# A change to a kernel

A Trainium2 kernel in raw Bass. Each change is traced through the code before it is run; then its result is given, and at the end why.

## The inputs

From the reference program:

~~~python
kernel_name = 'mk_seq_preln_d1_jaxref_r8_45c972'
~~~

The reference program's inputs, by name, type and shape:

~~~text
L0_attn_x: float32 [32, 256, 128]
L0_attn_Wq: float32 [4, 128, 128]
L0_attn_bq: float32 [4, 128]
L0_attn_Wk: float32 [4, 128, 128]
L0_attn_bk: float32 [4, 128]
L0_attn_Wv: float32 [4, 128, 128]
L0_attn_bv: float32 [4, 128]
L0_attn_Wo: float32 [4, 128, 128]
L0_attn_bo: float32 [4, 128]
L0_attn_u_bias: float32 [4, 16, 8]
L0_attn_W1: float32 [4, 512, 128]
L0_attn_b1: float32 [4, 512]
L0_attn_W2: float32 [4, 128, 512]
L0_attn_b2: float32 [4, 128]
L0_attn_ln1_w: float32 [4, 128]
L0_attn_ln1_b: float32 [4, 128]
L0_attn_ln2_w: float32 [4, 128]
L0_attn_ln2_b: float32 [4, 128]
L0_ffn_router_w: float32 [16, 128]
L0_ffn_correction_bias: float32 [16]
L0_ffn_gate_w: float32 [16, 128, 32]
L0_ffn_up_w: float32 [16, 128, 32]
L0_ffn_down_w: float32 [16, 32, 128]
L0_ffn_shared_gate_w: float32 [256, 128]
L0_ffn_shared_up_w: float32 [256, 128]
L0_ffn_shared_down_w: float32 [128, 256]
~~~

## The kernel

This version passes the check below. Parts that the changes do not touch are left out, as marked.

~~~python
from contextlib import ExitStack
import numpy as np
import concourse.bass as bass
from concourse import mybir
F32 = mybir.dt.float32
F32R = mybir.dt.float32r
BF16 = mybir.dt.bfloat16
ALU = mybir.AluOpType
ACT = mybir.ActivationFunctionType
AX_X = mybir.AxisListType.X
B, S, D = 32, 256, 128
H, HD = 16, 8
LAYERS, DI = 4, 512
T = S // 128
N = LAYERS * B
FC = DI // 128
SCALE = HD ** -0.5
PARTS_Q = (0, 0, 1)
PARTS_K = (0, 1, 0)
NP = len(PARTS_Q)
ROWS = 64
TILES = 128 // ROWS
PLACES = H // TILES
LANE = ROWS // HD
MROW = ROWS - 2
RING = 4
ROUNDS = 6
PR = 5
VR = 3
HW = 16
VW = 3 * HW
MASK = -1.0e30
STACK_DMAS = 3 * NP
PER = 4
LAG = 6
X_PARTS = 4
E, G, EH = 16, 4, 32
HS = 256
NT = B * T
GU = E * EH + HS
HIGH, LOW = 3.0e38, -3.0e38
def wait_alone(eng, sem, value, apart):
    if not isinstance(value, int):
        eng.wait_ge(sem, value)
        eng.sem_inc(apart, 1)
    elif value > 0:
        eng.wait_ge(sem, value)
def at_least(eng, sem, value):
    if not isinstance(value, int) or value > 0:
        eng.wait_ge(sem, value)
def capped(value, most):
    return min(value, most) if isinstance(value, int) else value
def f32r_parts(x):
    parts = []
    for _ in range(2):
        bits = x.astype(np.float32).view(np.uint32).astype(np.uint64)
        bits = (bits + 0x7FF + ((bits >> 12) & 1)) & 0xFFFFF000
        p = bits.astype(np.uint32).view(np.float32)
        parts.append(p)
        x = x - p.astype(np.float64)
    return parts
def product_of_parts(pe, out, w, x):
    pe.matmul(out, w[0], x[0], start=True, stop=False)
    pe.matmul(out, w[1], x[0], start=False, stop=False)
    return pe.matmul(out, w[0], x[1], start=False, stop=True)
def position_tables():
    inv = (1.0 / np.float32(10000.0) ** (np.arange(0, HD, 2, dtype=np.float32) / np.float32(HD))).astype(np.float64)
    angle = np.arange(S, dtype=np.float64)[:, None] * inv[None, :]
    sin, cos = np.sin(angle), np.cos(angle)
    per = (slice(None), slice(None), None, slice(None))
    whole = (TILES, HD, PLACES, S)
    s8, c8 = np.concatenate([sin, sin], axis=1).T, np.concatenate([cos, -cos], axis=1).T
    turn = np.stack([np.broadcast_to(s8[None][per], whole).reshape(128, S),
                     np.broadcast_to(c8[None][per], whole).reshape(128, S)], axis=1).astype(np.float32)
    parts = f32r_parts(np.ascontiguousarray(np.concatenate([cos, sin], axis=1).T))
    keys = np.zeros((TILES, HD, LANE, S), np.float32)
    for c, p in enumerate(PARTS_K):
        keys[:, :, NP + c] = parts[p]
    keys[:, HD - 1, LANE - 2:] = -1
    keys = keys.reshape(128, S)
    q, k = np.arange(128)[:, None], np.arange(128)[None, :]
    mask = np.where(k > q, np.float32(MASK), np.float32(0))
    def by_tile(m):
        return np.tile(m.reshape(128 // ROWS, ROWS, 128).transpose(1, 0, 2), (TILES, 1, 1))
    eye = np.eye(128, dtype=np.float32)
    halves = np.stack([by_tile(eye), by_tile(mask), by_tile(mask.T)], axis=1)
    return {"c_turn": turn.reshape(128, -1), "c_keys": keys, "c_eye": eye, "c_halves": halves.reshape(128, -1)}
def layers_program(nc, a, h_all):
    with ExitStack() as ctx:
        def sb(name, shape, dt=F32):
            return ctx.enter_context(nc.sbuf_tensor(name, shape, dt))
        def sem(name):
            return ctx.enter_context(nc.semaphore(name))
        bank = ctx.enter_context(nc.psum_tensor("bank", [128, 8, 512], F32))
        w_qkv = sb("w_qkv", [128, LAYERS, 4 * D])
        w_now = sb("w_now", [128, 2, 2, 3 * D], F32R)
        w_o = sb("w_o", [128, LAYERS, D])
        w_1 = sb("w_1", [128, DI])
        w_1_parts = sb("w_1_parts", [128, 2, DI], F32R)
        w_2 = sb("w_2", [128, LAYERS, FC, D])
        b_v = sb("b_v", [128, LAYERS, D])
        b_o = sb("b_o", [128, LAYERS, D])
        b_2 = sb("b_2", [128, LAYERS, D])
        ln_cols = sb("ln_cols", [128, LAYERS, 4])
        b_cols = sb("b_cols", [128, LAYERS, 4])
        u_cols = sb("u_cols", [128, LAYERS, 2])
        b_1 = sb("b_1", [128, LAYERS, FC])
        turn = sb("turn", [128, 2, S])
        eye_t = sb("eye_t", [128, 128])
        eye = eye_t[:]
        eye_half = sb("eye_half", [128, 2, 128], BF16)
        mask_half = sb("mask_half", [128, 2, 4, 128], BF16)
# ... lines 113 to 121 left out
        rstd1 = sb("rstd1", [128, T])
        xn1 = sb("xn1", [128, T, D])
        xn1T = sb("xn1T", [128, S])
        xn1T_parts = sb("xn1T_parts", [128, 2, S], F32R)
        turn_s = sb("turn_s", [128, S])
        turn_c = sb("turn_c", [128, S])
        rotated = sb("rotated", [128, S])
        base = sb("base", [128, 2, 3, S], F32R)
        v_tok = sb("v_tok", [128, VR, T, D])
        v_pad = sb("v_pad", [128, 2, T, H // 2, VW])
        qstack = sb("qstack", [128, RING, PLACES, S], F32R)
        kstack = sb("kstack", [128, RING, PLACES, S], F32R)
        rowmax = sb("rowmax", [128, T, TILES, PLACES])
# ... lines 135 to 157 left out
        consts_cast = sem("consts_cast")
# ... lines 159 to 175 left out
        xn1T_ready = sem("xn1T_ready")
        qkv_done = sem("qkv_done")
        weights_high = sem("weights_high")
        weights_now = sem("weights_now")
        xn1_high = sem("xn1_high")
        xn1_low = sem("xn1_low")
        v_ready = sem("v_ready")
        turn_steps = sem("turn_steps")
        rot_ready = sem("rot_ready")
        qk_first = sem("qk_first")
        qk_rest = sem("qk_rest")
        rot_first = sem("rot_first")
        rot_rest = sem("rot_rest")
        stack_landed = [sem(f"stack_landed{i}") for i in range(RING)]
        vpad_ready = sem("vpad_ready")
# ... lines 191 to 224 left out
        CONST_DMAS = 11
        SLOTS = range(-2, N + LAG)
        def layer(n):
            return n // B
        def live(n):
            return 0 <= n < N
        def place(half, j, c):
            return c % TILES, (2 * half + j) * 2 + c // TILES
        block = ctx.enter_context(nc.Block())
        @block.sync
        def _(sp):
# ... lines 236 to 238 left out
            for c in range(X_PARTS):
                w = B // X_PARTS
                sp.dma_start(h_all[:, c * w:(c + 1) * w], x_tiles[:, c * w:(c + 1) * w]).then_inc(x_landed[c], 16)
            sp.dma_start(w_qkv[:], a["w_qkv"].rearrange("l p n -> p l n")).then_inc(consts_landed, 16)
            sp.dma_start(ln_cols[:], a["ln_cols"].rearrange("p (l c) -> p l c", l=LAYERS)).then_inc(consts_landed, 16)
            sp.dma_start(b_cols[:], a["b_cols"].rearrange("p (l c) -> p l c", l=LAYERS)).then_inc(consts_landed, 16)
            sp.dma_start(u_cols[:], a["u_cols"].rearrange("p (l c) -> p l c", l=LAYERS)).then_inc(consts_landed, 16)
            sp.dma_start(b_v[:], a["b_v"].rearrange("(o l) n -> o l n", o=1).broadcast_to([128, LAYERS, D])).then_inc(consts_landed, 16)
            sp.dma_start(turn[:], a["c_turn"].rearrange("p (a n) -> p a n", a=2)).then_inc(consts_landed, 16)
            sp.dma_start(b_o[:], a["bo"].rearrange("(o l) n -> o l n", o=1).broadcast_to([128, LAYERS, D])).then_inc(consts_landed, 16)
            sp.dma_start(b_2[:], a["b2"].rearrange("(o l) n -> o l n", o=1).broadcast_to([128, LAYERS, D])).then_inc(consts_landed, 16)
            sp.dma_start(w_o[:], a["w_o"].rearrange("l p n -> p l n")).then_inc(consts_landed, 16)
            sp.dma_start(b_1[:], a["b_1"].rearrange("p (l c) -> p l c", l=LAYERS)).then_inc(consts_landed, 16)
            sp.dma_start(w_2[:], a["w_2"].rearrange("l (c p) n -> p l c n", p=128)).then_inc(consts_landed, 16)
            sp.dma_start(w_1[:], a["w_1"][0]).then_inc(w1_landed, 16)
            sp.wait_ge(stack_cleared, 1)
            sp.wait_ge(keys_placed, RING)
            def content(n):
                r = n % RING
                sp.wait_ge(qk_rest, n + 1)
                at_least(sp, scoresT_done, ROUNDS * (n - 3))
                for c in range(NP):
                    sp.dma_start(qstack[c:128:LANE, r].bitcast(F32), base[:, PARTS_Q[c], 0].bitcast(F32)
                                 ).then_inc(stack_landed[r], 16)
                    sp.dma_start(kstack[c:128:LANE, r].bitcast(F32), base[:, PARTS_K[c], 1].bitcast(F32)
                                 ).then_inc(stack_landed[r], 16)
                sp.wait_ge(rot_rest, n + 1)
                for c in range(NP):
                    sp.dma_start(qstack[NP + c:128:LANE, r].bitcast(F32), base[:, PARTS_Q[c], 2].bitcast(F32)
                                 ).then_inc(stack_landed[r], 16)
            def maxima(n):
                r = n % RING
                sp.wait_ge(maxrows_ready, n + 1)
                for i in range(2):
                    sp.dma_start(qstack[MROW + i:128:ROWS, r].bitcast(F32), maxrows[i * H:(i + 1) * H, :].bitcast(F32)
                                 ).then_inc(maxrows_landed, 16)
            for s in SLOTS:
                if live(s):
                    content(s)
                if live(s - 2):
                    maxima(s - 2)
                if s > 0 and s % B == B // 2 and layer(s) + 1 < LAYERS:
                    sp.wait_ge(w1_split, 2 * (layer(s) + 1))
                    sp.dma_start(w_1[:], a["w_1"][layer(s) + 1]).then_inc(w1_landed, 16)
        @block.tensor
        def _(pe):
            def f1(n):
                pe.wait_ge(xn1_ready, 2 * (n + 1))
                at_least(pe, qk_rest, n)
                for t in range(T):
                    last = pe.transpose(bank[:, 5, t * 128:(t + 1) * 128], xn1[:, t], eye)
                last.then_inc(xn1_turned, 1)
            def f2(n, half):
                b, p = 5 + half, layer(n) % 2
                x = [xn1T_parts[:, p] for p in range(2)]
                def w(i):
                    return [w_now[:, p, part, i * D:(i + 1) * D] for part in range(2)]
                if half == 0:
                    pe.wait_ge(xn1_low, n + 1)
                    pe.wait_ge(weights_now, layer(n) + 1)
                    product_of_parts(pe, bank[:, b, 0:S], w(0), x)
                    product_of_parts(pe, bank[:, b, S:2 * S], w(1), x).then_inc(qkv_done, 1)
                else:
                    at_least(pe, v_ready, n)
                    at_least(pe, h2_ready, n - 6)
                    product_of_parts(pe, bank[:, b, 0:S], w(2), x)
                    for t in range(T):
                        last = pe.matmul(bank[:, b, S + t * D:S + (t + 1) * D], xn1T[:, t * 128:(t + 1) * 128],
                                         w_qkv[:, layer(n), 3 * D:4 * D], start=True, stop=True)
                    last.then_inc(qkv_done, 1)
            def m_round(n, k):
                r = n % RING
                if k == 0:
                    pe.wait_ge(stack_landed[r], 16 * STACK_DMAS * (n // RING + 1))
                    at_least(pe, maxrows_ready, n)
                at_least(pe, max_done, ROUNDS * n + k)
                t, heads = (0, 4) if k < 2 else (1, 2)
                p0, wide = heads * (k - 2 * t), 512 // heads
                for half in range(2):
                    for b in range(TILES):
                        rows = slice(b * ROWS, (b + 1) * ROWS)
                        v = bank[:, b, :].rearrange("p (h k) -> p h k", h=heads)
                        pe.matmul(v[:, :, t * 128 + half * 64:wide], eye_half[rows, half],
                                  mask_half[rows, half, 0:heads, half * 64:128],
                                  start=(half == 0), stop=True, skip_group_check=True)
                for i in range(heads):
                    for b in range(TILES):
                        rows = slice(b * ROWS, b * ROWS + MROW)
                        last = pe.matmul(bank[:, b, i * wide:(i + 1) * wide],
                                         qstack[rows, r, p0 + i, t * 128:(t + 1) * 128],
                                         kstack[rows, r, p0 + i, 0:wide], start=False, stop=True,
                                         skip_group_check=True)
                last.then_inc(scores_done, 1)
            def m1(n):
                pe.wait_ge(max_split, 2 * (n + 1))
                for t in range(T):
                    last = pe.transpose(bank[0:2 * H, 0, t * 128:(t + 1) * 128],
                                        maxparts[:, t].rearrange("p a h -> p (a h)").bitcast(F32), eye)
                last.then_inc(max_turned, 1)
# ... lines 338 to 383 left out
            def b1(n):
                pe.wait_ge(context_out, n + 1)
                at_least(pe, xn2T_ready, n)
                for t in range(T):
                    for half in range(2):
                        c = t * S + half * 128
                        last = pe.transpose(bank[:, 7, c:c + 128], ctxT_raw[:, half, t * 128:(t + 1) * 128], eye)
                last.then_inc(context_turned, 1)
            def b2(n):
                pe.wait_ge(ctx_ready, n + 1)
                for t in range(T):
                    last = pe.transpose(bank[:, 7, t * 128:(t + 1) * 128], ctx_tok[:, t * D:(t + 1) * D], eye)
                last.then_inc(ctx_turned, 1)
            def b3(n):
                pe.wait_ge(ctxT_ready, n + 1)
                for t in range(T):
                    last = pe.matmul(bank[:, 7, t * 128:(t + 1) * 128], ctxT[:, t * 128:(t + 1) * 128],
                                     w_o[:, layer(n)], start=True, stop=True)
                last.then_inc(proj_done, 1)
            def b4(n):
                pe.wait_ge(xn2_ready, 2 * (n + 1))
                for t in range(T):
                    last = pe.transpose(bank[:, 7, t * 128:(t + 1) * 128], xn2[:, t], eye)
                last.then_inc(xn2_turned, 1)
            def up(n):
                pe.wait_ge(xn2_low, n + 1)
                pe.wait_ge(w1_split, 2 * (layer(n) + 1))
                pe.wait_ge(exp_done, min(ROUNDS * (n + 2) + 5, ROUNDS * N))
                for c in range(FC):
                    last = product_of_parts(pe, bank[:, 2 + c // 2, (c % 2) * S:(c % 2 + 1) * S],
                                            [w_1_parts[:, p, c * 128:(c + 1) * 128] for p in range(2)],
                                            [xn2T_parts[:, p] for p in range(2)])
                    if c % 2 == 1:
                        last.then_inc(up_done, 1)
            def down(n, t):
                if t == 0:
                    pe.wait_ge(gelu_done, FC * (n + 1))
                    pe.wait_ge(v_ready, min(n + 7, N))
                    at_least(pe, h2_ready, n)
                for c in range(FC):
                    last = pe.matmul(bank[:, 6, t * 128:(t + 1) * 128], hidden[:, c, t * 128:(t + 1) * 128],
                                     w_2[:, layer(n), c], start=(c == 0), stop=(c == FC - 1))
                if t == T - 1:
                    last.then_inc(down_done, 1)
            pe.wait_ge(consts_landed, 16 * CONST_DMAS)
            pe.wait_ge(squares_landed, 48)
            pe.wait_ge(consts_cast, 4)
            pe.wait_ge(prefilled, 2)
            for s in SLOTS:
# ... lines 433 to 466 left out
        def _(act):
            def exp_round(n, k):
                act.wait_ge(scoresT_done, ROUNDS * n + k + 1)
                g = ROUNDS * n + k - PR
                if g >= 0:
                    act.wait_ge(context_done, g // 3 + 1)
                act.activation(probs[:, (ROUNDS * n + k) % PR], bank[:, 2:4, :], ACT.Exp, scale=SCALE
                               ).then_inc(exp_done, 1)
            def xn1T_out(n):
                scale, bias = ln_cols[:, layer(n), 0:1], ln_cols[:, layer(n), 1:2]
                act.wait_ge(xn1_turned, n + 1)
                at_least(act, qkv_done, 2 * n)
                act.activation(xn1T[:], bank[:, 5, 0:S], ACT.Identity, scale=scale, bias=bias).then_inc(xn1T_ready, 1)
            def xn2T_out(n):
                scale, bias = ln_cols[:, layer(n), 2:3], ln_cols[:, layer(n), 3:4]
                act.wait_ge(xn2_turned, n + 1)
                at_least(act, up_done, 2 * n)
                act.activation(xn2T[:], bank[:, 7, 0:S], ACT.Identity, scale=scale, bias=bias).then_inc(xn2T_ready, 1)
            def split_first(n):
                act.wait_ge(qkv_done, 2 * n + 1)
                if n > 0:
                    act.wait_ge(stack_landed[(n - 1) % RING], 16 * STACK_DMAS * ((n - 1) // RING + 1))
                for src in range(2):
                    last = act.activation(base[:, 0, src], bank[:, 5, src * S:(src + 1) * S], ACT.Identity,
                                          bias=b_cols[:, layer(n), src:src + 1])
                last.then_inc(qk_first, 1)
            def context_copy(n):
                act.wait_ge(context_done, 2 * (n + 1))
                at_least(act, context_turned, n)
                act.copy(ctxT_raw[:].rearrange("p g c -> p (g c)"), bank[:, 4, :]).then_inc(context_out, 1)
            def ctxT_out(n):
                act.wait_ge(ctx_turned, n + 1)
                at_least(act, proj_done, n)
                act.copy(ctxT[:], bank[:, 7, 0:S]).then_inc(ctxT_ready, 1)
            def load_table(count, function):
                at_least(act, tables_loaded, count)
                act.activation(table_probe[:], expo[:, 0:1], function).then_inc(tables_loaded, 1)
            def gelu(n):
                for c in range(FC):
                    act.wait_ge(up_done, 2 * n + c // 2 + 1)
                    if c == 0:
                        at_least(act, down_done, n)
                    act.activation(hidden[:, c], bank[:, 2 + c // 2, (c % 2) * S:(c % 2 + 1) * S], ACT.Gelu,
                                   bias=b_1[:, layer(n), c:c + 1]).then_inc(gelu_done, 1)
            act.wait_ge(squares_landed, 48)
            for r in range(RING):
                act.copy(kstack[:, r], keys_f.unsqueeze(1).broadcast_to([128, PLACES, S])).then_inc(keys_placed, 1)
            act.wait_ge(keys_placed, RING)
            act.wait_ge(consts_landed, 16 * CONST_DMAS)
            act.wait_ge(consts_cast, 4)
            act.wait_ge(prefilled, 2)
            for s in SLOTS:
# ... lines 519 to 538 left out
        def _(dve):
            dve.memset(expo[:], -0.5).then_inc(prefilled, 1)
            dve.wait_ge(squares_landed, 48)
            dve.tensor_copy(eye_half[:], halves_f[:, 0]).then_inc(consts_cast, 1)
            for tile, i in ((mask_half, 1), (maskT_half, 2)):
                dve.tensor_copy(tile[:], halves_f[:, i].unsqueeze(2).broadcast_to([128, 2, 4, 128])
                                ).then_inc(consts_cast, 1)
            rounds = B // PER // X_PARTS
            for part in range(X_PARTS):
# ... lines 548 to 562 left out
            def norm_stats(stats, mv, stats_sem, mv_sem, n):
                for t in range(T):
                    last = dve.bn_stats(stats[:, t], h_all[:, n % B, t])
                last.then_inc(stats_sem, 1)
                dve.wait_ge(stats_sem, n + 1)
                for t in range(T):
                    last = dve.bn_aggr(mv[:, t], stats[:, t])
                last.then_inc(mv_sem, 1)
            def norm_apply(xn, mv, rstd, rstd_sem, used_sem, xn_sem, n):
                dve.wait_ge(rstd_sem, n + 1)
                at_least(dve, used_sem, n)
                for t in range(T):
                    dve.tensor_scalar(xn[:, t], h_all[:, n % B, t], mv[:, t, 0:1], rstd[:, t:t + 1],
                                      ALU.subtract, ALU.mult).then_inc(xn_sem, 1)
            def stats_1(n):
                at_least(dve, h2_ready, n - B + 1)
                norm_stats(stats1, mv1, stats1_done, mv1_ready, n)
            def apply_1(n):
                norm_apply(xn1, mv1, rstd1, rstd1_ready, xn1_turned, xn1_ready, n)
            def stats_2(n):
                dve.wait_ge(h1_ready, n + 1)
                norm_stats(stats2, mv2, stats2_done, mv2_ready, n)
            def apply_2(n):
                norm_apply(xn2, mv2, rstd2, rstd2_ready, xn2_turned, xn2_ready, n)
            def turn_q(n, half):
                if half == 0:
                    dve.wait_ge(qk_first, n + 1)
                else:
                    dve.wait_ge(qkv_done, 2 * (n + 1))
                at_least(dve, rot_ready, n)
                dve.scalar_tensor_tensor((turn_s, turn_c)[half][:], bank[:, 5 + half, 0:S],
                                         b_cols[:, layer(n), 2 + half:3 + half], turn[:, half], ALU.add, ALU.mult
                                         ).then_inc(turn_steps, 1)
            def v_out(n):
                at_least(dve, vpad_ready, n - VR + 1)
                dve.tensor_tensor(v_tok[:, n % VR], bank[:, 6, S:2 * S].rearrange("p (t c) -> p t c", t=T),
                                  b_v[:, layer(n)].unsqueeze(1).broadcast_to([128, T, D]), ALU.add
                                  ).then_inc(v_ready, 1)
            def split_rest(n):
                for src in range(2):
                    last = dve.scalar_tensor_tensor(base[:, 1, src], bank[:, 5, src * S:(src + 1) * S],
                                                    b_cols[:, layer(n), src:src + 1],
                                                    base[:, 0, src].bitcast(F32), ALU.add, ALU.subtract)
                last.then_inc(qk_rest, 1)
            def max_round(n, k):
                dve.wait_ge(scores_done, ROUNDS * n + k + 1)
                if k == 0:
                    at_least(dve, max_split, 2 * n)
                t, heads = (0, 4) if k < 2 else (1, 2)
                p0 = heads * (k - 2 * t)
                dve.tensor_reduce(rowmax[:, t, :, p0:p0 + heads],
                                  bank[:, 0:2, :].rearrange("p b (h c) -> p b h c", h=heads), AX_X, ALU.max
                                  ).then_inc(max_done, 1)
            def max_parts(n):
                dve.wait_ge(max_done, ROUNDS * (n + 1))
                at_least(dve, max_turned, n)
                m = rowmax[:].rearrange("p t b h -> p t (b h)")
                dve.tensor_copy(maxparts[:, :, 0], m).then_inc(max_split, 1)
                dve.wait_ge(max_split, 2 * n + 1)
                dve.tensor_tensor(maxparts[:, :, 1], m, maxparts[:, :, 0].bitcast(F32), ALU.subtract
                                  ).then_inc(max_split, 1)
            def maxrows_out(n):
                dve.wait_ge(max_turned, n + 1)
                at_least(dve, maxrows_landed, 32 * n)
                dve.tensor_copy(maxrows[:], bank[0:2 * H, 0, 0:S]).then_inc(maxrows_ready, 1)
            def divide(n):
                dve.wait_ge(context_turned, n + 1)
                v = bank[:, 7, :].rearrange("p (h w) -> p h w", w=HW)
                dve.reciprocal(rsum[:], v[:, :, HD]).then_inc(rsum_ready, 1)
                dve.wait_ge(rsum_ready, n + 1)
                at_least(dve, ctx_turned, n)
                dve.tensor_tensor(ctx_tok[:].rearrange("p (h w) -> p h w", w=HD), v[:, :, 0:HD],
                                  rsum[:].unsqueeze(2).broadcast_to([128, T * H, HD]), ALU.mult
                                  ).then_inc(ctx_ready, 1)
            def resid_1(n):
                h = h_all[:, n % B].rearrange("p t c -> p (t c)")
                dve.wait_ge(bo_added, n + 1)
                dve.wait_ge(proj_done, n + 1)
                dve.tensor_tensor(h, bank[:, 7, 0:S], h, ALU.add).then_inc(h1_ready, 1)
            def resid_2(n):
                h = h_all[:, n % B].rearrange("p t c -> p (t c)")
                dve.wait_ge(b2_added, n + 1)
                dve.wait_ge(down_done, n + 1)
                dve.tensor_tensor(h, bank[:, 6, 0:S], h, ALU.add).then_inc(h2_ready, 1)
            dve.wait_ge(consts_landed, 16 * CONST_DMAS)
            dve.tensor_tensor(b_cols[:, :, 2:4], b_cols[:, :, 2:4], u_cols[:], ALU.add).then_inc(consts_cast, 1)
            dve.wait_ge(consts_cast, 4)
            for s in SLOTS:
                for k in range(ROUNDS):
                    if live(s - 2):
                        max_round(s - 2, k)
                    if k == 0 and live(s):
                        turn_q(s, 1)
                        v_out(s)
                    if k == 0 and live(s - 5):
                        apply_2(s - 5)
                    if k == 1 and live(s):
                        turn_q(s, 0)
                        split_rest(s)
                    if k == 2 and live(s + 1):
                        apply_1(s + 1)
                    if k == 3 and live(s - 4):
                        divide(s - 4)
                    if k == 4 and live(s + 2):
# ... lines 667 to 678 left out
        def _(pool):
# ... lines 680 to 682 left out
            pool.memset(v_pad[:, :, :, :, HD:HD + 1], 1.0)
            pool.memset(v_pad[:, :, :, :, 2 * HW + HD:2 * HW + HD + 1], 1.0).then_inc(prefilled, 1)
            pool.wait_ge(prefilled, 2)
            with pool.Fori(0, B // PER) as c:
                wait_alone(pool, mv0_ready, c + 1, apart_pool)
                pool.tensor_scalar(ve0[:], mv0[:, :, 1], 1e-5, None, ALU.add).then_inc(ve0_ready, 1)
                pool.wait_ge(ve0_ready, c + 1)
                pool.tensor_tensor(rstd0[:], ve0[:], expo[:, 0:PER * T], ALU.pow).then_inc(rstd0_ready, 1)
            pool.wait_ge(consts_landed, 16 * CONST_DMAS)
            pool.wait_ge(consts_cast, 4)
            def power(ve, mv, rstd, mv_sem, ve_sem, rstd_sem, n):
                pool.wait_ge(mv_sem, n + 1)
                pool.tensor_scalar(ve[:], mv[:, :, 1], 1e-6, None, ALU.add).then_inc(ve_sem, 1)
                pool.wait_ge(ve_sem, n + 1)
                pool.tensor_tensor(rstd[:], ve[:], expo[:, 0:T], ALU.pow).then_inc(rstd_sem, 1)
            def split_qkv(ly):
                at_least(pool, qkv_done, 2 * B * (ly - 1))
                w, high = w_qkv[:, ly, 0:3 * D], w_now[:, ly % 2, 0]
                pool.tensor_copy(high, w).then_inc(weights_high, 1)
                pool.wait_ge(weights_high, ly + 1)
                pool.tensor_tensor(w_now[:, ly % 2, 1], w, high.bitcast(F32), ALU.subtract).then_inc(weights_now, 1)
            def split_w1(ly):
                at_least(pool, up_done, 2 * B * ly)
                pool.wait_ge(w1_landed, 16 * (ly + 1))
                pool.tensor_copy(w_1_parts[:, 0], w_1[:]).then_inc(w1_split, 1)
                pool.wait_ge(w1_split, 2 * ly + 1)
                pool.tensor_tensor(w_1_parts[:, 1], w_1[:], w_1_parts[:, 0].bitcast(F32), ALU.subtract
                                   ).then_inc(w1_split, 1)
            def xn1_split(n):
                pool.wait_ge(xn1T_ready, n + 1)
                at_least(pool, qkv_done, 2 * n)
                pool.tensor_copy(xn1T_parts[:, 0], xn1T[:]).then_inc(xn1_high, 1)
                pool.wait_ge(xn1_high, n + 1)
                pool.tensor_tensor(xn1T_parts[:, 1], xn1T[:], xn1T_parts[:, 0].bitcast(F32), ALU.subtract
                                   ).then_inc(xn1_low, 1)
            def xn2_split(n):
                pool.wait_ge(xn2T_ready, n + 1)
                at_least(pool, up_done, 2 * n)
                pool.tensor_copy(xn2T_parts[:, 0], xn2T[:]).then_inc(xn2_high, 1)
                pool.wait_ge(xn2_high, n + 1)
                pool.tensor_tensor(xn2T_parts[:, 1], xn2T[:], xn2T_parts[:, 0].bitcast(F32), ALU.subtract
                                   ).then_inc(xn2_low, 1)
            def turned(n):
                pool.wait_ge(turn_steps, 2 * (n + 1))
                at_least(pool, rot_rest, n)
                pool.tensor_tensor(rotated[:], turn_s[:], turn_c[:], ALU.add).then_inc(rot_ready, 1)
                pool.wait_ge(rot_ready, n + 1)
                if n > 0:
                    pool.wait_ge(stack_landed[(n - 1) % RING], 16 * STACK_DMAS * ((n - 1) // RING + 1))
                pool.tensor_copy(base[:, 0, 2], rotated[:]).then_inc(rot_first, 1)
                pool.wait_ge(rot_first, n + 1)
                pool.tensor_tensor(base[:, 1, 2], rotated[:], base[:, 0, 2].bitcast(F32), ALU.subtract
                                   ).then_inc(rot_rest, 1)
            def v_padded(n):
                pool.wait_ge(v_ready, n + 1)
                at_least(pool, context_done, 2 * (n - 1))
                for t in range(T):
                    last = pool.tensor_copy(v_pad[:, n % 2, t].rearrange("p g (j w) -> p g j w", w=HW)[:, :, 0:3:2, 0:HD],
                                            v_tok[:, n % VR, t].rearrange("p (g j w) -> p g j w", j=2, w=HD))
                last.then_inc(vpad_ready, 1)
            def add_row(n, rows, read_sem, value, added_sem):
                pool.wait_ge(read_sem, value)
                h = h_all[:, n % B]
                pool.tensor_tensor(h, h, rows[:, layer(n)].unsqueeze(1).broadcast_to([128, T, D]), ALU.add
                                   ).then_inc(added_sem, 1)
            split_qkv(0)
            split_w1(0)
            for s in SLOTS:
                for k in range(ROUNDS):
                    if k == 0 and live(s - 5):
                        power(ve2, mv2, rstd2, mv2_ready, ve2_ready, rstd2_ready, s - 5)
                    if k == 1 and live(s):
                        turned(s)
                    if k == 1 and live(s - 5):
                        add_row(s - 5, b_2, xn2_ready, 2 * (s - 4), b2_added)
                    if k == 1 and s > B and (s - 5) % B == 0 and live(s - 5):
                        split_w1(layer(s - 5))
                    if k == 2 and live(s - 2):
                        v_padded(s - 2)
                    if k == 3 and live(s - 5):
                        xn2_split(s - 5)
                    if k == 3 and live(s - 3):
                        add_row(s - 3, b_o, xn1_ready, 2 * (s - 2), bo_added)
                    if k == 4 and live(s + 1):
                        xn1_split(s + 1)
                    if k == 4 and live(s + 2):
                        power(ve1, mv1, rstd1, mv1_ready, ve1_ready, rstd1_ready, s + 2)
                    if k == 5 and live(s + 5) and (s + 5) % B == 0 and s > 0:
                        split_qkv(layer(s + 5))
def experts_program(nc, a, h_all, out):
    with ExitStack() as ctx:
        def sb(name, shape, dt=F32):
            return ctx.enter_context(nc.sbuf_tensor(name, shape, dt))
        def sem(name):
            return ctx.enter_context(nc.semaphore(name))
        bank = ctx.enter_context(nc.psum_tensor("ebank", [128, 8, 512], F32))
        GT = 4
        NG = NT // GT
# ... lines 781 to 854 left out
        WEIGHT_DMAS = 5
        ROUTE, GROUP_LINKS = 17, 10
        FIRST, LAST = 2, 6
        def live(n):
            return not isinstance(n, int) or 0 <= n < NG
        def live_tile(n):
            return not isinstance(n, int) or 0 <= n < NT
        def slots(eng, slot):
            for q in range(-2, 2 * FIRST):
                slot(q, q % 2)
            with eng.Fori(FIRST, LAST) as g:
                for v in range(2):
                    slot(2 * g + v, v)
            for q in range(2 * LAST, NG + 1):
                slot(q, q % 2)
# ... lines 870 to 873 left out
            def load(q, v):
                if live(q):
                    wait_alone(sp, x1_ready, q - 1, apart_sp)
                    sp.dma_start(xin[:, v % 2], x_groups[q]).then_inc(xin_landed[v % 2], 16)
# ... lines 878 to 884 left out
            def slot(q, v):
                if not (isinstance(q, int) and q < -1):
                    load(q + 3, v + 3)
                if live(q - 1):
                    wait_alone(sp, out_ready, GT * q, apart_sp)
                    sp.dma_start(out_groups[q - 1], ot[:, (v - 1) % 2]).then_inc(out_landed[(v - 1) % 2], 16)
# ... lines 891 to 897 left out
            def x_turn(q):
                pe.wait_ge(xn_ready, q + 1)
                at_least(pe, score_ready, q)
                for t in range(GT):
                    last = pe.transpose(bank[:, 6, t * 128:(t + 1) * 128], xn[:, t], eye[:])
                last.then_inc(xn_turned, 1)
            def router(q, v):
                pe.wait_ge(xT_ready, q + 1)
                for t in range(GT):
                    last = pe.matmul(bank[:, 6, t * E:(t + 1) * E], xT[:, v % 2, t], w_router[:],
                                     start=True, stop=True)
                last.then_inc(logits_done, 1)
            def product(n, v, u, i):
                if i == 0:
                    at_least(pe, act_ready, n - 1)
                if u == 0 and i == 0:
                    pe.wait_ge(xT_low, n // GT + 1)
                last = product_of_parts(pe, bank[:, 3 * (u % 2) + i, :],
                                        [xT_parts[:, v % 2, p, u] for p in range(2)],
                                        [w_in_parts[:, p, i * 512:(i + 1) * 512] for p in range(2)])
                if i == 2:
                    last.then_inc(in_done, 1)
            def h_turn(n, u, half):
                if half == 0:
                    pe.wait_ge(hw_ready, n + 1)
                    at_least(pe, out_ready, n)
                else:
                    pe.wait_ge(hT_ready, 2 * n + 1)
                for i in range(3):
                    c = 3 * half + i
                    src = hw[:, u % 2, c * 128:(c + 1) * 128] if c < E * EH // 128 else \
                        act_all[:, u % 2, c * 128:(c + 1) * 128]
                    last = pe.transpose(bank[:, 7, i * 128:(i + 1) * 128], src, eye[:])
                last.then_inc(h_turned, 1)
            def down(n):
                pe.wait_ge(hT_ready, 2 * (n + 1))
                for c in range(GU // 128):
                    last = pe.matmul(bank[:, 7, 0:D], hT[:, c], w_down[:, c], start=(c == 0),
                                     stop=(c == GU // 128 - 1))
                last.then_inc(down_done, 1)
# ... lines 938 to 959 left out
            def half_out(n, half):
                act.wait_ge(h_turned, 2 * n + half + 1)
                if half == 0:
                    at_least(act, down_done, n)
                act.copy(hT[:, 3 * half:3 * half + 3].rearrange("p c n -> p (c n)"), bank[:, 7, 0:384]
                         ).then_inc(hT_ready, 1)
# ... lines 966 to 994 left out
        def _(dve):
# ... lines 996 to 1007 left out
            def residual(q, v):
                dve.wait_ge(xin_landed[v % 2], 16 * (q // 2 + 1))
                h = h_groups[:, q]
                dve.tensor_tensor(h, xin[:, v % 2], h, ALU.add).then_inc(x1_ready, 1)
                wait_alone(dve, x1_ready, q + 1, apart_dve)
                for t in range(GT):
                    last = dve.bn_stats(stats[:, t], h_groups[:, q, t])
                last.then_inc(stats_done, 1)
                wait_alone(dve, stats_done, q + 1, apart_dve)
                for t in range(GT):
                    last = dve.bn_aggr(mv[:, t], stats[:, t])
                last.then_inc(mv_ready, 1)
            def norm(q):
                dve.wait_ge(rstd_ready, q + 1)
                at_least(dve, xn_turned, q)
                for t in range(GT):
                    last = dve.tensor_scalar(xn[:, t], h_groups[:, q, t], mv[:, t, 0:1], rstd[:, t:t + 1],
                                             ALU.subtract, ALU.mult)
                last.then_inc(xn_ready, 1)
            step = [0]
            def link(q, ins):
                step[0] += 1
                ins.then_inc(route, 1)
                wait_alone(dve, route, ROUTE * q + step[0], apart_dve)
# ... lines 1032 to 1049 left out
            def routing_groups_2(q):
                for t in range(GT):
                    last = dve.match_replace(gout[:, t], grep[:, t], gs[:, t, 0:10], LOW)
                link(q, last)
                link(q, dve.tensor_tensor(kept[:], gout[:, :, 6:10], gs[:, :, 6:10], ALU.is_equal))
                link(q, dve.tensor_scalar(pen[:], kept[:], LOW, None, ALU.mult))
                assert step[0] == GROUP_LINKS, step[0]
            def routing_experts(q, v):
# ... lines 1058 to 1071 left out
                assert step[0] == ROUTE, step[0]
                dve.tensor_scalar(wsum1[:], wsum[:], 1e-20, None, ALU.add).then_inc(route_end, 1)
                dve.wait_ge(route_end, 2 * q + 1)
                dve.reciprocal(winv[:], wsum1[:]).then_inc(route_end, 1)
                dve.wait_ge(route_end, 2 * q + 2)
                at_least(dve, hw_ready, GT * (q - 1))
                dve.tensor_tensor(combine[:, v % 2], wsel[:], winv[:].unsqueeze(2).broadcast_to([128, GT, E]),
                                  ALU.mult).then_inc(combine_ready, 1)
            def gating(n, u):
                g = bank[:, 3 * (u % 2):3 * (u % 2) + 3].rearrange("p b c -> p (b c)")
                at_least(dve, h_turned, 2 * (n - 1))
                at_least(dve, hw_ready, n - 1)
                dve.wait_ge(gate_ready, n + 1)
                dve.tensor_tensor(act_all[:, u % 2], g[:, GU:2 * GU], gate_act[:, u % 2], ALU.mult
                                  ).then_inc(act_ready, 1)
            def result(n, v, u):
                dve.wait_ge(down_done, n + 1)
                if u == 0 and not (isinstance(n, int) and n < 2 * GT):
                    dve.wait_ge(out_landed[v % 2], 16 * (n // (2 * GT)))
                dve.tensor_tensor(ot[:, v % 2, u], bank[:, 7, 0:D], h_tiles[:, n], ALU.add).then_inc(out_ready, 1)
            def slot(q, v):
                for u in range(GT):
# ... lines 1094 to 1110 left out
        def _(pool):
            pool.wait_ge(filled, 1)
            def slot(q, v):
                for u in range(GT):
                    n = GT * q + u - 1
                    if u == 2 and live(q + 2):
                        wait_alone(pool, mv_ready, q + 3, apart_pool)
                        pool.tensor_scalar(ve[:], mv[:, :, 1], 1e-5, None, ALU.add).then_inc(ve_ready, 1)
                        pool.wait_ge(ve_ready, q + 3)
                        pool.tensor_tensor(rstd[:], ve[:], expo[:], ALU.pow).then_inc(rstd_ready, 1)
# ... lines 1121 to 1126 left out
                    if live_tile(n):
# ... lines 1128 to 1132 left out
                        pool.tensor_tensor(hw[:, (u - 1) % 2].rearrange("p (e h) -> p e h", e=E),
                                           act_all[:, (u - 1) % 2, 0:E * EH].rearrange("p (e h) -> p e h", e=E),
                                           c.unsqueeze(2).broadcast_to([128, E, EH]), ALU.mult).then_inc(hw_ready, 1)
            slots(pool, slot)
def kernel(**inputs):
    import concourse.bacc as bacc
    from concourse.bass_utils import run_bass_kernel_spmd
    def i(name):
        return np.asarray(inputs[name])
    heads = np.empty((TILES, PLACES), np.int64)
    for hd in range(H):
        half, c, j = hd // 8, hd % 8 // 2, hd % 2
        heads[c % TILES, (2 * half + j) * 2 + c // TILES] = hd
    feature = (heads[:, None, :] * HD + np.arange(HD)[None, :, None]).reshape(D)
    other = (heads[:, None, :] * HD + (np.arange(HD)[None, :, None] + HD // 2) % HD).reshape(D)
    wq, bq, u = i("L0_attn_Wq"), i("L0_attn_bq"), i("L0_attn_u_bias").reshape(LAYERS, D)
    arrays = {
        "x": i("L0_attn_x"),
        "w_qkv": np.concatenate([wq[:, feature], i("L0_attn_Wk")[:, feature], wq[:, other], i("L0_attn_Wv")],
                                axis=1).transpose(0, 2, 1),
        "b_cols": np.stack([bq[:, feature], i("L0_attn_bk")[:, feature], bq[:, feature], bq[:, other]], axis=1).reshape(LAYERS * 4, D).T,
        "u_cols": np.stack([u[:, feature], u[:, other]], axis=1).reshape(LAYERS * 2, D).T,
        "b_v": i("L0_attn_bv"),
        "w_o": i("L0_attn_Wo").transpose(0, 2, 1),
        "bo": i("L0_attn_bo"),
        "w_1": i("L0_attn_W1").transpose(0, 2, 1),
        "b_1": i("L0_attn_b1").reshape(LAYERS * FC, 128).T,
        "w_2": i("L0_attn_W2").transpose(0, 2, 1),
        "b2": i("L0_attn_b2"),
        "ln_cols": np.stack([i("L0_attn_ln1_w"), i("L0_attn_ln1_b"), i("L0_attn_ln2_w"), i("L0_attn_ln2_b")],
                            axis=1).reshape(LAYERS * 4, D).T,
        "router": i("L0_ffn_router_w").T,
# ... lines 1165 to 1174 left out
    a = {name[3:]: nc.dram_tensor(name, x.shape, mybir.dt.from_np(x.dtype), kind="ExternalInput").ap()
         for name, x in arrays.items()}
    out = nc.dram_tensor("out", (B, S, D), F32, kind="ExternalOutput").ap()
    with nc.sbuf_tensor("h_all", [128, B, T, D], F32) as h_all:
# ... lines 1179 to 1183 left out
~~~

## The check

Each version is built for the chip and then run in the instruction-level simulator with its race detector on. The run must end, and the outputs must be finite and agree with the reference within bounds. A version can fail by a data race, a semaphore race, a deadlock, NaN or inf, wrong values, a read of memory that it has not written, or a refusal by the build. The simulator fills memory that was never written with NaN and refuses most reads of bytes that still belong to an earlier tile.

## Change 1, to the kernel above

~~~diff
--- before.py
+++ after.py
@@ -69,7 +69,7 @@
     sin, cos = np.sin(angle), np.cos(angle)
     per = (slice(None), slice(None), None, slice(None))
     whole = (TILES, HD, PLACES, S)
-    s8, c8 = np.concatenate([sin, sin], axis=1).T, np.concatenate([cos, -cos], axis=1).T
+    s8, c8 = np.concatenate([sin, sin], axis=1).T, np.concatenate([-cos, cos], axis=1).T
     turn = np.stack([np.broadcast_to(s8[None][per], whole).reshape(128, S),
                      np.broadcast_to(c8[None][per], whole).reshape(128, S)], axis=1).astype(np.float32)
     parts = f32r_parts(np.ascontiguousarray(np.concatenate([cos, sin], axis=1).T))
@@ -92,8 +92,8 @@
         def sem(name):
             return ctx.enter_context(nc.semaphore(name))
         bank = ctx.enter_context(nc.psum_tensor("bank", [128, 8, 512], F32))
-        w_qkv = sb("w_qkv", [128, LAYERS, 4 * D])
-        w_now = sb("w_now", [128, 2, 2, 3 * D], F32R)
+        w_qkv = sb("w_qkv", [128, LAYERS, 3 * D])
+        w_now = sb("w_now", [128, 2, 2, 2 * D], F32R)
         w_o = sb("w_o", [128, LAYERS, D])
         w_1 = sb("w_1", [128, DI])
         w_1_parts = sb("w_1_parts", [128, 2, DI], F32R)
@@ -102,8 +102,8 @@
         b_o = sb("b_o", [128, LAYERS, D])
         b_2 = sb("b_2", [128, LAYERS, D])
         ln_cols = sb("ln_cols", [128, LAYERS, 4])
-        b_cols = sb("b_cols", [128, LAYERS, 4])
-        u_cols = sb("u_cols", [128, LAYERS, 2])
+        b_cols = sb("b_cols", [128, LAYERS, 3])
+        u_cols = sb("u_cols", [128, LAYERS, 1])
         b_1 = sb("b_1", [128, LAYERS, FC])
         turn = sb("turn", [128, 2, S])
         eye_t = sb("eye_t", [128, 128])
@@ -125,6 +125,7 @@
         xn1T_parts = sb("xn1T_parts", [128, 2, S], F32R)
         turn_s = sb("turn_s", [128, S])
         turn_c = sb("turn_c", [128, S])
+        turn_x = sb("turn_x", [128, S])
         rotated = sb("rotated", [128, S])
         base = sb("base", [128, 2, 3, S], F32R)
         v_tok = sb("v_tok", [128, VR, T, D])
@@ -181,6 +182,7 @@
         xn1_low = sem("xn1_low")
         v_ready = sem("v_ready")
         turn_steps = sem("turn_steps")
+        turn_landed = sem("turn_landed")
         rot_ready = sem("rot_ready")
         qk_first = sem("qk_first")
         qk_rest = sem("qk_rest")
@@ -253,6 +255,12 @@
             sp.dma_start(w_1[:], a["w_1"][0]).then_inc(w1_landed, 16)
             sp.wait_ge(stack_cleared, 1)
             sp.wait_ge(keys_placed, RING)
+            def exchange(n):
+                sp.wait_ge(turn_steps, 2 * n + 1)
+                at_least(sp, rot_ready, n)
+                for c in range(4):
+                    o = 32 * (c ^ 1)
+                    sp.dma_start(turn_x[32 * c:32 * c + 32], turn_c[o:o + 32]).then_inc(turn_landed, 16)
             def content(n):
                 r = n % RING
                 sp.wait_ge(qk_rest, n + 1)
@@ -274,6 +282,7 @@
                                  ).then_inc(maxrows_landed, 16)
             for s in SLOTS:
                 if live(s):
+                    exchange(s)
                     content(s)
                 if live(s - 2):
                     maxima(s - 2)
@@ -301,10 +310,9 @@
                 else:
                     at_least(pe, v_ready, n)
                     at_least(pe, h2_ready, n - 6)
-                    product_of_parts(pe, bank[:, b, 0:S], w(2), x)
                     for t in range(T):
                         last = pe.matmul(bank[:, b, S + t * D:S + (t + 1) * D], xn1T[:, t * 128:(t + 1) * 128],
-                                         w_qkv[:, layer(n), 3 * D:4 * D], start=True, stop=True)
+                                         w_qkv[:, layer(n), 2 * D:3 * D], start=True, stop=True)
                     last.then_inc(qkv_done, 1)
             def m_round(n, k):
                 r = n % RING
@@ -585,15 +593,16 @@
             def apply_2(n):
                 norm_apply(xn2, mv2, rstd2, rstd2_ready, xn2_turned, xn2_ready, n)
             def turn_q(n, half):
-                if half == 0:
-                    dve.wait_ge(qk_first, n + 1)
+                dve.wait_ge(qk_first, n + 1)
+                if half == 1:
+                    at_least(dve, turn_landed, 64 * n)
                 else:
-                    dve.wait_ge(qkv_done, 2 * (n + 1))
-                at_least(dve, rot_ready, n)
-                dve.scalar_tensor_tensor((turn_s, turn_c)[half][:], bank[:, 5 + half, 0:S],
-                                         b_cols[:, layer(n), 2 + half:3 + half], turn[:, half], ALU.add, ALU.mult
+                    at_least(dve, rot_ready, n)
+                dve.scalar_tensor_tensor((turn_s, turn_c)[half][:], bank[:, 5, 0:S],
+                                         b_cols[:, layer(n), 2:3], turn[:, half], ALU.add, ALU.mult
                                          ).then_inc(turn_steps, 1)
             def v_out(n):
+                dve.wait_ge(qkv_done, 2 * (n + 1))
                 at_least(dve, vpad_ready, n - VR + 1)
                 dve.tensor_tensor(v_tok[:, n % VR], bank[:, 6, S:2 * S].rearrange("p (t c) -> p t c", t=T),
                                   b_v[:, layer(n)].unsqueeze(1).broadcast_to([128, T, D]), ALU.add
@@ -645,18 +654,18 @@
                 dve.wait_ge(down_done, n + 1)
                 dve.tensor_tensor(h, bank[:, 6, 0:S], h, ALU.add).then_inc(h2_ready, 1)
             dve.wait_ge(consts_landed, 16 * CONST_DMAS)
-            dve.tensor_tensor(b_cols[:, :, 2:4], b_cols[:, :, 2:4], u_cols[:], ALU.add).then_inc(consts_cast, 1)
+            dve.tensor_tensor(b_cols[:, :, 2:3], b_cols[:, :, 2:3], u_cols[:], ALU.add).then_inc(consts_cast, 1)
             dve.wait_ge(consts_cast, 4)
             for s in SLOTS:
                 for k in range(ROUNDS):
                     if live(s - 2):
                         max_round(s - 2, k)
                     if k == 0 and live(s):
-                        turn_q(s, 1)
                         v_out(s)
                     if k == 0 and live(s - 5):
                         apply_2(s - 5)
                     if k == 1 and live(s):
+                        turn_q(s, 1)
                         turn_q(s, 0)
                         split_rest(s)
                     if k == 2 and live(s + 1):
@@ -697,7 +706,7 @@
                 pool.tensor_tensor(rstd[:], ve[:], expo[:, 0:T], ALU.pow).then_inc(rstd_sem, 1)
             def split_qkv(ly):
                 at_least(pool, qkv_done, 2 * B * (ly - 1))
-                w, high = w_qkv[:, ly, 0:3 * D], w_now[:, ly % 2, 0]
+                w, high = w_qkv[:, ly, 0:2 * D], w_now[:, ly % 2, 0]
                 pool.tensor_copy(high, w).then_inc(weights_high, 1)
                 pool.wait_ge(weights_high, ly + 1)
                 pool.tensor_tensor(w_now[:, ly % 2, 1], w, high.bitcast(F32), ALU.subtract).then_inc(weights_now, 1)
@@ -724,8 +733,9 @@
                                    ).then_inc(xn2_low, 1)
             def turned(n):
                 pool.wait_ge(turn_steps, 2 * (n + 1))
+                pool.wait_ge(turn_landed, 64 * (n + 1))
                 at_least(pool, rot_rest, n)
-                pool.tensor_tensor(rotated[:], turn_s[:], turn_c[:], ALU.add).then_inc(rot_ready, 1)
+                pool.tensor_tensor(rotated[:], turn_s[:], turn_x[:], ALU.add).then_inc(rot_ready, 1)
                 pool.wait_ge(rot_ready, n + 1)
                 if n > 0:
                     pool.wait_ge(stack_landed[(n - 1) % RING], 16 * STACK_DMAS * ((n - 1) // RING + 1))
@@ -751,14 +761,14 @@
                 for k in range(ROUNDS):
                     if k == 0 and live(s - 5):
                         power(ve2, mv2, rstd2, mv2_ready, ve2_ready, rstd2_ready, s - 5)
-                    if k == 1 and live(s):
-                        turned(s)
                     if k == 1 and live(s - 5):
                         add_row(s - 5, b_2, xn2_ready, 2 * (s - 4), b2_added)
                     if k == 1 and s > B and (s - 5) % B == 0 and live(s - 5):
                         split_w1(layer(s - 5))
                     if k == 2 and live(s - 2):
                         v_padded(s - 2)
+                    if k == 2 and live(s):
+                        turned(s)
                     if k == 3 and live(s - 5):
                         xn2_split(s - 5)
                     if k == 3 and live(s - 3):
@@ -1144,14 +1154,13 @@
         half, c, j = hd // 8, hd % 8 // 2, hd % 2
         heads[c % TILES, (2 * half + j) * 2 + c // TILES] = hd
     feature = (heads[:, None, :] * HD + np.arange(HD)[None, :, None]).reshape(D)
-    other = (heads[:, None, :] * HD + (np.arange(HD)[None, :, None] + HD // 2) % HD).reshape(D)
     wq, bq, u = i("L0_attn_Wq"), i("L0_attn_bq"), i("L0_attn_u_bias").reshape(LAYERS, D)
     arrays = {
         "x": i("L0_attn_x"),
-        "w_qkv": np.concatenate([wq[:, feature], i("L0_attn_Wk")[:, feature], wq[:, other], i("L0_attn_Wv")],
+        "w_qkv": np.concatenate([wq[:, feature], i("L0_attn_Wk")[:, feature], i("L0_attn_Wv")],
                                 axis=1).transpose(0, 2, 1),
-        "b_cols": np.stack([bq[:, feature], i("L0_attn_bk")[:, feature], bq[:, feature], bq[:, other]], axis=1).reshape(LAYERS * 4, D).T,
-        "u_cols": np.stack([u[:, feature], u[:, other]], axis=1).reshape(LAYERS * 2, D).T,
+        "b_cols": np.stack([bq[:, feature], i("L0_attn_bk")[:, feature], bq[:, feature]], axis=1).reshape(LAYERS * 3, D).T,
+        "u_cols": u[:, feature].T,
         "b_v": i("L0_attn_bv"),
         "w_o": i("L0_attn_Wo").transpose(0, 2, 1),
         "bo": i("L0_attn_bo"),
~~~

### Trace

1. Hunks in order.
   - `position_tables`: `c8` becomes `[-cos, cos]`; feeds `turn[:, 1]`.
   - `w_qkv` shrinks to 3*D, `w_now` to 2*D, `b_cols` to 3 columns, `u_cols` to 1.
   - New SBUF `turn_x` [128, S] and semaphore `turn_landed`.
   - SP: new `exchange(n)`, four DMAs `turn_c` to `turn_x`, issued before `content`.
   - PE `f2`: the third product into bank 6 columns 0:S goes; v weights move to 2*D:3*D.
   - DVE `turn_q`: both halves read bank 5; waits change. `v_out` gains a `qkv_done` wait. Half 1 moves from k=0 to k=1, before half 0.
   - DVE preamble: bias add on column 2:3.
   - Pool: `split_qkv` width; `turned` waits on `turn_landed`, reads `turn_x`, moves to k=2 after `v_padded`.
   - Host: `other` removed from the three arrays.

2. Is the partition exchange the right permutation? `feature` reshapes (TILES, HD, PLACES) with PLACES = 8, so partition = 64*tile + 8*d + place. The old `other` used (d + 4) % 8, which is a move of 32 partitions within a 64-partition tile. `o = 32 * (c ^ 1)` gives 0 from 32, 32 from 0, 64 from 96, 96 from 64. The blocks match, place for place.

3. Are the signs right? The old term at d was q[other]*c8_old[d], with +cos for d<4 and -cos for d>=4. The new `turn_c` at d is q[d]*c8_new[d], and `turn_x` at d holds it for d' = (d+4)%8. For d=0, d'=4 and c8_new[4] = +cos(angle 0), as before. For d=5, d'=1 gives -cos(angle 1), as c8_old[5] did. The bias travels too: column 2 is bq + u in `feature` order, and its exchanged value is what `bq[:, other] + u[:, other]` supplied. Values agree.

4. Shapes. `w_qkv` on the host is 3*D wide in the order q, k, v; `f2` uses w(0), w(1) from `w_now` of width 256, and v from 256:384. `split_qkv` copies 0:2*D into `w_now[:, ly % 2, 0]`, also 256. `b_cols` is reshaped (LAYERS*3, D).T, so the DMA view gives c=3. `u[:, feature].T` is (128, 4), so c=1, equal to the [128, 4, 1] tile and the 2:3 slice. Columns 0 and 1 used by `split_first` keep their meaning. `consts_cast` still totals 1+2+1 = 4, and no constant DMA was added or dropped.

5. Which increment meets SP's `turn_steps` wait of 2n+1? In slot s, k=1, DVE issues `turn_q(s, 1)` first, then `turn_q(s, 0)`. For n=0, value 1 is the completion of the `turn_c` write; for n=127, value 255 likewise. VectorE's queue is strict FIFO by the Trainium skill's section on engine and sequencer instructions, and both increments sit on the engine instructions. The order of the calls therefore matters, and the diff puts half 1 first.

6. Can `turn_c` be overwritten while the DMAs read it? `turn_q(n, 1)` waits `turn_landed` 64*n, and each exchange gives 4*16 = 64. For n=1 that is all four DMAs of exchange(0). The skill's DMA page warns that DMAs sharing a semaphore can fill each other's count. Here the four of one exchange are awaited only at their full total, and exchange(n+1) cannot start before `turn_steps` 2n+3, whose increment follows DVE's wait for 64*(n+1). No later completion can stand in for an earlier one.

7. `turn_x`: who writes before Pool reads? Pool waits `turn_landed` 64*(n+1) before the add, so all 128 partitions have landed. Rewriting is held by SP's `at_least(sp, rot_ready, n)`, incremented by the Pool add that reads it. `turn_s` keeps the `rot_ready` n wait in half 0. `rotated` keeps `rot_rest` n. Every reuse edge is present. The DMA ranges are separate 32-partition blocks of SBUF, stepped by dim 0 only, fp32 to fp32, legal on SP.

8. PSUM bank 5: now read twice by DVE before `split_rest`. Does it collide with ACT or PE? Both halves wait `qk_first` n+1, attached to ACT's last read, which itself followed `qkv_done` 2n+1, so the products are complete. PE's next writer, `f1(n+1)`, waits `qk_rest` n+1, incremented by `split_rest` issued after both reads on the FIFO queue. ACT's next read needs `xn1_turned` from that `f1`. Bank 5 is serial.

9. Bank 6: the removed wait of old half 1, `qkv_done` 2(n+1), reappears in `v_out`. PE's `down` waits `v_ready` min(n+7, N) before overwriting, and `f2` half 1 waits `v_ready` n and `h2_ready` n-6. Columns 0:S are now written only by `down`, whose first matmul has `start=(c == 0)`, and read only by `resid_2`. Nothing reads the removed product.

10. Deadlock question: Pool `turned(s)` now depends on SP `exchange(s)`, which sits behind `content(s-1)` and `maxima(s-3)`. Does `maxima(s-3)` need something later than Pool slot s? It needs `maxrows_out(s-3)`, whose call lies in left-out DVE lines. PE's `m_round(s-2, 0)` waits `maxrows_ready` s-2, and DVE opens slot s with `max_round(s-2, 0)`. So that call must precede slot s on DVE for the passing code to run. `content(s-1)` needs `rot_rest` s, from Pool `turned(s-1)`, whose exchange was already issued by SP before that content. No cycle there.

11. Pool move: `turned(s)` now follows `v_padded(s-2)`, which waits `v_ready` s-1 and `context_done` 2(s-3), that is context up to s-4. ACT's `exp_round` chain already requires that context before round 2 of s-3. Context s-4 needs `maxima(s-4)`, issued in SP slot s-2, and no data of head batch s. Users of `rot_rest` s+1 are `content(s)`, then `split_first(s+1)`; the latter needs `xn1_split(s+1)` at Pool k=4, after `turned(s)` in either version. DVE's `turn_q(s, 0)` needs only `turned(s-1)`.

12. Middle trip s=37: `split_w1(1)` now precedes `turned(37)`. It waits `up_done` 64, i.e. up(31), and `w1_landed` 32 from SP slot 16. Up(31) needs `exp_done` 203 in batch 33 and `w1_split` 2, none tied to rotation 37. DVE slot 37 needs turned(36). The PE loop body is left out, but no printed wait joins up(31) to turned(37).

13. First and last trips: n=0 skips `rot_ready` 0 and `turn_landed` 0; exchange(0) waits 1. At n=127 Pool waits 64*128 = 8192, exactly the total of increments. Slots past 127 issue no exchange. SBUF changes by -2048 (`w_qkv`), -2048 (`w_now`), +1024 bytes (`turn_x`), so space falls.

14. Weighing: no fault followed from any step. The riskiest new access is the DMA read of `turn_c` against the next `turn_q(n, 1)`, closed by `at_least(dve, turn_landed, 64 * n)`; next comes the added SP-to-Pool dependency, closed by steps 10 and 11. The left-out loop bodies leave a small remainder. The forecast is that the version passes.

Verdict before the run: it passes the check (chance of passing: 90 in 100).

### Result

The version passed the check. It also gave the right result on a Trainium2 chip.

## Why change 1 passed

A near version failed with a data race:

~~~text
PsumBankConflict: PSUM bank conflict (core 0): Activation READ(bank) and the earlier DVE READ(bank) both use PSUM bank 5, partitions 0-31, and nothing orders them: the earlier instruction is DVE instruction #208 and engine Activation is only synchronized with DVE instructions through #203.
[cut]
~~~

From that version to this one:

~~~diff
--- before.py
+++ after.py
@@ -594,6 +594,6 @@
                 norm_apply(xn2, mv2, rstd2, rstd2_ready, xn2_turned, xn2_ready, n)
             def turn_q(n, half):
+                dve.wait_ge(qk_first, n + 1)
                 if half == 1:
-                    dve.wait_ge(qkv_done, 2 * n + 1)
                     at_least(dve, turn_landed, 64 * n)
                 else:
@@ -609,5 +609,4 @@
                                   ).then_inc(v_ready, 1)
             def split_rest(n):
-                dve.wait_ge(qk_first, n + 1)
                 for src in range(2):
                     last = dve.scalar_tensor_tensor(base[:, 1, src], bank[:, 5, src * S:(src + 1) * S],
@@ -663,9 +662,9 @@
                         max_round(s - 2, k)
                     if k == 0 and live(s):
-                        turn_q(s, 1)
                         v_out(s)
                     if k == 0 and live(s - 5):
                         apply_2(s - 5)
                     if k == 1 and live(s):
+                        turn_q(s, 1)
                         turn_q(s, 0)
                         split_rest(s)
~~~

The easiest break is PSUM bank 5. `split_first` (ACT) and both `turn_q` halves (DVE) now read it once the products are done. In `turn_q`, `dve.wait_ge(qk_first, n + 1)` puts DVE behind the increment on ACT's last read. `split_rest` follows on DVE's queue, and PE's `f1(n+1)` waits for its `qk_rest`.

For bank 5 the near version had only `dve.wait_ge(qkv_done, 2 * n + 1)` in half 1. `split_first` waits for the same count, so it released both engines together. The `qk_first` wait stood in `split_rest`, after both `turn_q` reads. Its run reported `Activation READ(bank)` against an earlier `DVE READ(bank)` on bank 5, partitions 0-31, with ACT synchronized with DVE only through #203, not #208. The pair is likely `split_first` and `turn_q`; the message names no function. In the kernel before the change, half 0 waited for `qk_first`, and half 1 read bank 6.

The rule comes from the message and the Trainium skill's PSUM page: two different engines on one bank and quadrant must be ordered, reads against reads included. The page states that the overlap raises `PSUM_COLLISION` on trn2. The near version on a chip: not run.

The trace in hindsight. The forecast was right. Step 8 decided it: `qk_first` sits on ACT's last read and both DVE halves wait for it. Step 11 has a false statement, "needs only `turned(s-1)`": `turn_q(s, 0)` waits for `qk_first` s+1 as well as `rot_ready` s. The conclusion stands, since `split_first(s)` needs the stacks of s-1, not `turned(s)`. Its list of users of `rot_rest` s+1 omits `turned(s+1)`, which comes later on Pool's own queue and so adds no cycle. Step 13's byte count omits the 16 bytes per partition that `b_cols` and `u_cols` each lose, which does not alter its conclusion. Steps 10 and 12 lean on left-out loop bodies of DVE and PE, and step 9's "written only by `down`" leaves PE lines unseen. The run reached its end with right values, which settles those deadlock doubts for the simulator, and the chip run gave the right result too.

To carry over. When a change moves a VectorE read to a PSUM bank that ScalarE also reads, check for a wait on ScalarE's last read before the first VectorE read; a shared wait on the matmul's semaphore orders neither reader against the other.
